# A change to a kernel

A Trainium2 kernel in raw Bass. Each change is traced through the code before it is run; then its result is given, and at the end why.

## The inputs

The reference program's inputs, by name, type and shape:

~~~text
x: float32 [3125, 64]
src: int32 [100000]
dst: int32 [100000]
edge_type_100: int32 [100000]
L0_gnn_W1: float32 [64, 64]
L0_gnn_b1: float32 [64]
L0_gnn_g1: float32 [64]
L0_gnn_be1: float32 [64]
L0_gnn_rm1: float32 [64]
L0_gnn_rv1: float32 [64]
L0_gnn_W2: float32 [64, 64]
L0_gnn_b2: float32 [64]
L0_gnn_g2: float32 [64]
L0_gnn_be2: float32 [64]
L0_gnn_rm2: float32 [64]
L0_gnn_rv2: float32 [64]
L1_gnn_W1: float32 [128, 128]
L1_gnn_b1: float32 [128]
L1_gnn_W2: float32 [128, 64]
L1_gnn_b2: float32 [64]
L2_gnn_init_rel: float32 [100, 64]
L2_gnn_c1_w_in: float32 [64, 128]
L2_gnn_c1_w_out: float32 [64, 128]
L2_gnn_c1_w_loop: float32 [64, 128]
L2_gnn_c1_w_rel: float32 [64, 128]
L2_gnn_c1_loop_rel: float32 [1, 64]
L2_gnn_c1_bias: float32 [128]
L2_gnn_c1_gamma: float32 [128]
L2_gnn_c1_beta: float32 [128]
L2_gnn_c2_w_in: float32 [128, 64]
L2_gnn_c2_w_out: float32 [128, 64]
L2_gnn_c2_w_loop: float32 [128, 64]
L2_gnn_c2_w_rel: float32 [128, 64]
L2_gnn_c2_loop_rel: float32 [1, 128]
L2_gnn_c2_bias: float32 [64]
L2_gnn_c2_gamma: float32 [64]
L2_gnn_c2_beta: float32 [64]
L3_gnn_W: float32 [64, 64]
L3_gnn_b: float32 [64]
L3_gnn_gamma: float32 [64]
L3_gnn_beta: float32 [64]
~~~

## The kernel

This version passes the check below. Parts that the changes do not touch are left out, as marked.

~~~python
from contextlib import ExitStack
import numpy as np
import concourse.bass as bass
from concourse import mybir
F32 = mybir.dt.float32
BF16 = mybir.dt.bfloat16
I32 = mybir.dt.int32
I16 = mybir.dt.int16
ALU = mybir.AluOpType
ACT = mybir.ActivationFunctionType
AX = mybir.AxisListType
P = 128
NODES = 3125
BLOCKS = 25
LO = NODES // BLOCKS
D = 64
EDGES = 100000
HALF = EDGES // 2
HP = P // 2
COLS = -(-HALF // HP)
LAST = HALF - (HP - 1) * COLS
BUCKETS = 2 * BLOCKS
TILES = HALF // P + HALF // P + BUCKETS + 2
GROUP = 4
GROUPS = TILES // GROUP
SLOTS = TILES * P
BANK = 512
BANKS = -(-NODES // BANK)
RELS = 100
# ... lines 30 to 35 stand in the diff
assert TILES % GROUP == 0 and TILES % CH == 0 and STEPS * 2 * SCATTER == COLS
assert HALF // P * 2 + 1 + BUCKETS <= TILES
def dft(d):
    n = np.arange(d)[:, None] * np.arange(d // 2)[None, :] * (2 * np.pi / d)
# ... lines 40 to 68 left out
        self.sem = ctx.enter_context(nc.semaphore(name))
        self.base = 0
class Chain:
    def __init__(self, eng, signal):
        self.eng, self.of, self.n, self.turn = eng, signal, signal.base, 0
    def __call__(self, ins):
        self.n += 1
        ins.then_inc(self.of.sem, 1)
        self.eng.wait_ge(self.of.sem, self.n + self.turn)
# ... lines 78 to 80 left out
    def close(self):
        self.of.base = self.n
def gnn_stack(nc, a, out):
    ctx = ExitStack()
    with ctx:
        used = {}
        def sb(name, shape, dt, c=ctx):
            used[name] = used.get(name, 0) + 1
            if used[name] > 1:
                name = f"{name}_{used[name]}"
            return c.enter_context(nc.sbuf_tensor(name, shape, dt))
        def signal(name):
            return Signal(ctx, nc, name)
        psum = ctx.enter_context(nc.psum_tensor("psum", [P, 8 * BANK], F32))
        load = signal("load")
        store = signal("store")
        vec = signal("vec")
        act_step = signal("act_step")
        pe_step = signal("pe_step")
        pool_step = signal("pool_step")
        passed = signal("passed")
# ... lines 102 to 107 stand in the diff
        loop_d = {d: nc.dram_tensor(f"loop_term{d}", [LO, BLOCKS * d], F32, kind="Internal").ap()
                  for d in (64, 128)}
        cst = sb("cst", [P, 3 * P + 8 + BLOCKS], F32)
        ident, before = cst[:, 0:P], cst[:, P:2 * P]
        iota = cst[:, 2 * P:3 * P]
# ... lines 113 to 115 left out
        lo_s = sb("lo_s", [P, TILES + GROUP], F32)
        gidx_s = sb("gidx_s", [P, TILES + 2 * GROUP], I32)
        bucket_r = sb("bucket_r", [1, GROUP + TILES], I16)
        deg_half = sb("deg_half", [LO, BUCKETS], F32)
        deg_in = sb("deg_in", [LO, BLOCKS], F32)
        ones_f = sb("ones_f", [P, P], F32)
# ... lines 122 to 128 stand in the diff
        rel2 = sb("rel2", [RELS, 2 * D], F32)
        sort = ExitStack()
        with sort:
            src_i = sb("src_i", [P, COLS], I32, sort)
            dst_i = sb("dst_i", [P, COLS], I32, sort)
            typ_i = sb("typ_i", [P, COLS], I32, sort)
            src_f = sb("src_f", [P, COLS], F32, sort)
            key = sb("key", [P, COLS], F32, sort)
            tmp = sb("tmp", [P, COLS], F32, sort)
            run = sb("run", [P, COLS], F32, sort)
            rank = sb("rank", [P, COLS], F32, sort)
            mask = sb("mask", [P, COLS], F32, sort)
            rec = sb("rec", [P, COLS, 4], F32, sort)
            row_i = sb("row_i", [P, COLS], I32, sort)
            cnt = sb("cnt", [P, BLOCKS], F32, sort)
            tot = sb("tot", [P, BLOCKS, 2], F32, sort)
            tot_i = sb("tot_i", [P, BLOCKS, 2], I32, sort)
            nt = sb("nt", [P, BLOCKS, 2], F32, sort)
            incl = sb("incl", [P, BLOCKS, 2], F32, sort)
# ... lines 148 to 153 stand in the diff
            with nc.Block() as block:
# ... lines 155 to 167 stand in the diff
            with nc.Block() as block:
                @block.sync
                def _(sp):
                    sp.dma_start(cst[:], a["const_small"]).then_inc(load.sem, 16)
                    n = 1
                    for t, name in ((src_i, "src"), (dst_i, "dst"), (typ_i, "edge_type_100")):
                        for h in range(2):
                            at = a[name][h * HALF:(h + 1) * HALF]
                            full = at[0:(HP - 1) * COLS].rearrange("(p c) -> p c", c=COLS)
                            rest = at[(HP - 1) * COLS:HALF].rearrange("(p c) -> p c", p=1)
                            sp.dma_start(t[h * HP:h * HP + HP - 1, :], full).then_inc(load.sem, 16)
                            sp.dma_start(t[h * HP + HP - 1:h * HP + HP, 0:LAST], rest).then_inc(load.sem, 16)
                            n += 2
                    sp.dma_start(rec_d[0:SLOTS, :].rearrange("(p t) w -> p (t w)", p=P),
                                 empty[:].rearrange("p t w -> p (t w)")).then_inc(store.sem, 16)
                    sp.wait_ge(load.sem, load.base + 16 * n)
                    sp.wait_ge(store.sem, store.base + 16)
                    load.base += 16 * n
                    store.base += 16
            with nc.Block() as block:
                @block.vector
# ... lines 189 to 201 stand in the diff
                    link(v.tensor_scalar(run[:], tmp[:], 1.0, None, ALU.mult))
                    link(v.tensor_scalar(base[:, 0:1], in_half[1], float(NODES), None, ALU.mult))
                    link(v.tensor_scalar(rec[:, :, 1], run[:], base[:, 0:1], None, ALU.add))
# ... lines 205 to 216 left out
            with nc.Block() as block:
                @block.tensor
                def _(pe):
                    nc.tensor.matmul(psum[:, 0:BLOCKS], before, cnt[:], start=True, stop=True)
                    for h in range(2):
                        last = nc.tensor.matmul(psum[:, BANK * (h + 1):BANK * (h + 1) + BLOCKS],
                                                in_half[h].to_broadcast([P, P]), cnt[:],
                                                start=True, stop=True)
                    last.then_inc(pe_step.sem, 1)
                @block.vector
                def _(dve):
                    link = Chain(dve, vec)
                    v = nc.vector
                    dve.wait_ge(pe_step.sem, pe_step.base + 1)
# ... lines 231 to 236 left out
                    link(v.tensor_copy(nt[:], tot_i[:]))
                    link(v.tensor_scalar(nt[:], nt[:], 1.0, None, ALU.max))
                    flat = nt[:].rearrange("p k h -> p (k h)")
# ... lines 240 to 245 stand in the diff
                    link(v.tensor_scalar(base[:], incl[:, :, 0], in_half[0], float(P), ALU.mult, ALU.mult))
                    link(v.tensor_scalar(base2[:], incl[:, :, 1], in_half[1], float(P), ALU.mult, ALU.mult))
                    link(v.tensor_tensor(base[:], base[:], base2[:], ALU.add))
# ... lines 249 to 271 left out
            with nc.Block() as block:
                @block.vector
                def _(dve):
                    def stage(h, first):
# ... lines 276 to 287 stand in the diff
                        for h in range(2):
                            pool.wait_ge(st_made.sem, k * 4 + 2 * h + 2)
                            pool.sem_inc(passed.sem)
                            for c in range(SCATTER):
                                nc.gpsimd.indirect_dma_start(
                                    rec_d, bass.IndirectOffsetOnAxis(ap=st_row[h][:, c:c + 1], axis=0),
                                    st_rec[h][:, c, :], None).then_inc(st_sent[h].sem, 16)
# ... lines 295 to 308 stand in the diff
                    sp.dma_start(rec_s[:].rearrange("p t w -> p (t w)"),
                                 rec_d[0:SLOTS, :].rearrange("(p t) w -> p (t w)", p=P)).then_inc(load.sem, 16)
                    sp.wait_ge(load.sem, load.base + 16)
                    load.base += 16
            with nc.Block() as block:
                @block.vector
                def _(dve):
# ... lines 316 to 318 left out
                    link(v.memset(lo_s[:], -1.0))
                    link(v.tensor_copy(lo_s[:, 0:TILES], rec_s[:, :, 0]))
                    link(v.memset(gidx_s[:], 0))
# ... lines 322 to 428 stand in the diff
        projected, evacuated = signal("projected"), signal("evacuated")
        with nc.Block() as block:
            @block.vector
            def _(dve):
# ... lines 433 to 454 stand in the diff
            with nc.Block() as block:
                @block.vector
                def _(dve):
                    link = Chain(dve, vec)
                    v = nc.vector
                    link(v.tensor_copy(parts[:, :, 0:D], h))
                    link(v.tensor_tensor(rem[:], h, parts[:, :, 0:D], ALU.subtract))
                    link(v.tensor_copy(parts[:, :, D:2 * D], rem[:]))
                    link(v.tensor_tensor(parts[:, :, 2 * D:3 * D], rem[:], parts[:, :, D:2 * D], ALU.subtract))
                    link.close()
            with nc.Block() as block:
                @block.tensor
                def _(pe):
                    with pe.Fori(0, BLOCKS // BLOCKS5) as i:
                        pe.wait_ge(agg_out.sem, i * BLOCKS5 + agg_out.base)
                        for k in range(BLOCKS5):
                            for s in range(BLOCKS):
                                mm = nc.tensor.matmul(psum[0:LO, k * BANK:k * BANK + 3 * D],
# ... lines 473 to 475 left out
                            mm.then_inc(agg_done.sem, 1)
                @block.vector
                def _(dve):
                    with dve.Fori(0, BLOCKS // BLOCKS5) as i:
                        for k in range(BLOCKS5):
                            dve.wait_ge(agg_done.sem, i * BLOCKS5 + k + 1 + agg_done.base)
                            nc.vector.tensor_reduce(
                                res[:, bass.ds(i * BLOCKS5 + k, 1), :].rearrange("p a f -> p (a f)"),
                                psum[0:LO, k * BANK:k * BANK + 3 * D].rearrange("p (c f) -> p f c", c=3),
                                AX.X, ALU.add).then_inc(agg_out.sem, 1)
                    dve.wait_ge(agg_out.sem, agg_out.base + BLOCKS)
            agg_done.base += BLOCKS
            agg_out.base += BLOCKS
        def project(ins, K, ws, res, M):
            C = len(ins)
            with ExitStack() as c:
                stage = sb("stage", [LO, C, BLOCKS5, K], F32, c)
                turn = sb("turn", [K, BLOCKS5, C * LO], F32, c)
                with nc.Block() as block:
                    @block.scalar
                    def _(act):
                        with act.Fori(0, BLOCKS // BLOCKS5) as i:
                            act.wait_ge(turned.sem, i * BLOCKS5 + turned.base)
                            for n in range(C):
                                nc.scalar.copy(stage[:, n, :, :], ins[n][:, bass.ds(i * BLOCKS5, BLOCKS5), :]).then_inc(staged.sem, 1)
                            for k in range(BLOCKS5):
                                act.wait_ge(turned.sem, i * BLOCKS5 + k + 1 + turned.base)
                                act.wait_ge(projected.sem, i * BLOCKS5 + projected.base)
                                nc.scalar.copy(turn[:, k, :], psum[0:K, k * BANK:k * BANK + C * LO]).then_inc(copied.sem, 1)
                    @block.tensor
                    def _(pe):
                        with pe.Fori(0, BLOCKS // BLOCKS5) as i:
                            pe.wait_ge(staged.sem, i * C + C + staged.base)
                            pe.wait_ge(copied.sem, i * BLOCKS5 + copied.base)
                            pe.sem_inc(passed.sem)
                            for k in range(BLOCKS5):
                                for n in range(C):
                                    mm = nc.tensor.transpose(psum[0:K, k * BANK + n * LO:k * BANK + (n + 1) * LO],
                                                             stage[:, n, k, :], ident[0:LO, 0:LO])
                                mm.then_inc(turned.sem, 1)
                            pe.wait_ge(evacuated.sem, i + evacuated.base)
                            for k in range(BLOCKS5):
                                pe.wait_ge(copied.sem, i * BLOCKS5 + k + 1 + copied.base)
                                for n in range(C):
                                    mm = nc.tensor.matmul(psum[0:LO, 5 * BANK + k * P:5 * BANK + k * P + M],
# ... lines 521 to 524 left out
                    def _(dve):
                        with dve.Fori(0, BLOCKS // BLOCKS5) as i:
                            dve.wait_ge(projected.sem, i * BLOCKS5 + BLOCKS5 + projected.base)
                            nc.vector.tensor_copy(
                                res[:, bass.ds(i * BLOCKS5, BLOCKS5), :],
                                psum[0:LO, 5 * BANK:5 * BANK + BLOCKS5 * P].rearrange("p (k m) -> p k m", m=P)[:, :, 0:M],
                            ).then_inc(evacuated.sem, 1)
                        dve.wait_ge(evacuated.sem, evacuated.base + BLOCKS // BLOCKS5)
# ... lines 533 to 544 left out
                def _(dve):
                    link = Chain(dve, vec)
                    steps(nc.vector, link)
                    link.close()
# ... lines 549 to 551 left out
                def _(act):
                    link = Chain(act, act_step)
                    link(step())
                    link.close()
# ... lines 556 to 558 left out
                def _(sp):
                    for dst, src in pairs:
                        sp.dma_start(dst, src).then_inc(load.sem, 16)
                    sp.wait_ge(load.sem, load.base + 16 * len(pairs))
            load.base += 16 * len(pairs)
        def store_all(pairs):
            with nc.Block() as block:
                @block.sync
                def _(sp):
                    for dst, src in pairs:
                        sp.dma_start(dst, src).then_inc(store.sem, 16)
                    sp.wait_ge(store.sem, store.base + 16 * len(pairs))
# ... lines 571 to 593 left out
        def batch_norm(y, m, gamma, beta):
            with ExitStack() as c:
# ... lines 596 to 598 left out
                def total(src, finish):
                    vector_steps(lambda v, link: link(v.tensor_reduce(part_sum[:], src.rearrange("p b m -> p m b"), AX.X, ALU.add)))
                    with nc.Block() as block:
                        @block.tensor
                        def _(pe):
                            nc.tensor.matmul(psum[0:LO, 0:m], ones_f[0:LO, 0:LO], part_sum[:],
                                             start=True, stop=True).then_inc(pe_step.sem, 1)
                        @block.vector
                        def _(dve):
                            dve.wait_ge(pe_step.sem, pe_step.base + 1)
                            link = Chain(dve, vec)
                            finish(nc.vector, link)
                            link.close()
# ... lines 612 to 619 left out
                def scale(v, link):
                    link(v.tensor_tensor(stat[:], stat[:], gamma, ALU.mult))
                    link(v.tensor_tensor(y, y, over_nodes(stat[:], m), ALU.mult))
# ... lines 623 to 629 stand in the diff
            w = sb("l0_w", [D, 2, D], F32, c)
            load_all([(vs[:, i, :], row(f"L0_gnn_{n}", D)) for i, n in enumerate(vectors)]
                     + [(w[:, i, :], a[f"L0_gnn_W{i + 1}"]) for i in range(2)])
            at = {n: vs[:, i, :] for i, n in enumerate(vectors)}
# ... lines 634 to 692 left out
        RING = 4
# ... lines 694 to 699 left out
        def edge_pass(d, acc, rel_parts):
            W = 3 * d // 2
            RS = 2 * d
# ... lines 703 to 864 left out
                def _(pe):
                    for j, (to, lhs, rhs, turned_) in enumerate(jobs):
                        k, m = to.shape
                        where = psum[0:k, j * BANK:j * BANK + m]
                        mm = nc.tensor.transpose(where, lhs, rhs) if turned_ else \
                            nc.tensor.matmul(where, lhs, rhs, start=True, stop=True)
                        mm.then_inc(pe_step.sem, 1)
                @block.vector
                def _(dve):
                    link = Chain(dve, vec)
                    for j, (to, *_) in enumerate(jobs):
                        k, m = to.shape
                        dve.wait_ge(pe_step.sem, pe_step.base + j + 1)
                        link(nc.vector.tensor_copy(to, psum[0:k, j * BANK:j * BANK + m]))
                    link.close()
            pe_step.base += len(jobs)
        load_all([(rel[:], a["L2_gnn_init_rel"])])
        def comp_layer(c, n, d, m, feats, rel_in, res, rel_next):
            W = 3 * d // 2
# ... lines 884 to 1000 left out
    for name, value in {**inputs, **constants()}.items():
# ... lines 1002 to 1008 left out
~~~

## The check

Each version is built for the chip and then run in the instruction-level simulator with its race detector on. The run must end, and the outputs must be finite and agree with the reference within bounds. A version can fail by a data race, a semaphore race, a deadlock, NaN or inf, wrong values, a read of memory that it has not written, or a refusal by the build. The simulator fills memory that was never written with NaN and refuses most reads of bytes that still belong to an earlier tile.

## Change 1, to the kernel above

~~~diff
--- before.py
+++ after.py
@@ -30,6 +30,9 @@
 CH = 104
 NCH = TILES // CH
 EPS = 1e-5
+QUAD = 4
+VR = 3
+SHIFT = 8
 SCATTER = 23
 STEPS = COLS // (2 * SCATTER)
 BLOCKS5 = 5
@@ -102,6 +105,8 @@
         rec_d = nc.dram_tensor("sorted_edges", [SLOTS + P, 4], F32, kind="Internal").ap()
         typ_d = nc.dram_tensor("sorted_types", [TILES + 2 * GROUP, P], BF16, kind="Internal").ap()
         adj_d = nc.dram_tensor("adj_saved", [LO, BLOCKS * NODES], BF16, kind="Internal").ap()
+        quads_d = nc.dram_tensor("fours", [1, (TILES + QUAD) * 4], I16, kind="Internal").ap()
+        bank_d = nc.dram_tensor("tile_banks", [2, TILES], F32, kind="Internal").ap()
         x_d = nc.dram_tensor("x_saved", [LO, BLOCKS * D], F32, kind="Internal").ap()
         table_d = {d: nc.dram_tensor(f"gather_table{d}", [2 * NODES, d], F32, kind="Internal").ap()
                    for d in (64, 128)}
@@ -122,7 +127,10 @@
         one_col = cst[:, 3 * P + 3:3 * P + 4]
         ones_b = sb("ones_b", [P, 1], BF16)
         first_tile_i = sb("first_tile_i", [1, BUCKETS + 2], I32)
-        x = sb("x", [LO, BLOCKS, D], F32)
+        first_tile_f = sb("first_tile_f", [P, BLOCKS], F32)
+        start_col = sb("start_col", [P, 1], F32)
+        x_room = sb("x", [P, max(BLOCKS * D, 2 * (TILES + QUAD))], F32)
+        x = x_room[0:LO, 0:BLOCKS * D].rearrange("p (s d) -> p s d", s=BLOCKS)
         dinv = sb("dinv", [LO, BLOCKS], F32)
         dinv_half = sb("dinv_half", [LO, BLOCKS, 2], F32)
         rel = sb("rel", [RELS, D], F32)
@@ -148,6 +156,14 @@
             base = sb("base", [P, BLOCKS], F32, sort)
             base2 = sb("base2", [P, BLOCKS], F32, sort)
             empty = sb("empty", [P, TILES, 4], F32, sort)
+            dst_lo = sb("dst_lo", [P, COLS], F32, sort)
+            dst_block = sb("dst_block", [P, COLS], F32, sort)
+            zero_b = sb("zero_b", [P, P], BF16, sort)
+            oh_slo = [sb(f"oh_slo{h}", [P, SCATTER, LO], BF16, sort) for h in range(2)]
+            oh_sbk = [sb(f"oh_sbk{h}", [P, SCATTER, BUCKETS], BF16, sort) for h in range(2)]
+            oh_dlo = [sb(f"oh_dlo{h}", [P, SCATTER, LO], BF16, sort) for h in range(2)]
+            oh_dbk = [sb(f"oh_dbk{h}", [P, SCATTER, BLOCKS], BF16, sort) for h in range(2)]
+            deg_made, deg_used = signal("deg_made"), signal("deg_used")
             st_rec = [sb(f"st_rec{h}", [P, SCATTER, 4], F32, sort) for h in range(2)]
             st_row = [sb(f"st_row{h}", [P, SCATTER], I32, sort) for h in range(2)]
             st_made, st_sent = signal("staged"), [signal(f"sent{h}") for h in range(2)]
@@ -155,13 +171,14 @@
                 @block.vector
                 def _(dve):
                     link = Chain(dve, vec)
-                    for t, v in ((src_i, -1), (dst_i, 0), (typ_i, 0)):
+                    for t, v in ((src_i, -1), (dst_i, -1), (typ_i, 0)):
                         link(nc.vector.memset(t[:], v))
                     link(nc.vector.memset(empty[:, :, 0], -1.0))
                     link(nc.vector.memset(empty[:, :, 1], 0.0))
                     link(nc.vector.memset(empty[:, :, 2], float(P - 1)))
                     link(nc.vector.memset(empty[:, :, 3], 0.0))
                     link(nc.vector.memset(rank[:], 0.0))
+                    link(nc.vector.memset(zero_b[:], 0.0))
                     link(nc.vector.memset(ones_f[:], 1.0))
                     link(nc.vector.memset(ones_b[:], 1.0))
                     link.close()
@@ -189,13 +206,17 @@
                 def _(dve):
                     link = Chain(dve, vec)
                     v = nc.vector
+                    def divide(n, lo, block):
+                        link(v.tensor_scalar(row_i[:], n, 1.0 / BLOCKS, 0.02, ALU.mult, ALU.add))
+                        link(v.tensor_copy(tmp[:], row_i[:]))
+                        link(v.scalar_tensor_tensor(key[:], tmp[:], -float(BLOCKS), n, ALU.mult, ALU.add))
+                        link(v.tensor_scalar(mask[:], key[:], 0.0, None, ALU.is_lt))
+                        link(v.tensor_tensor(lo, tmp[:], mask[:], ALU.subtract))
+                        link(v.scalar_tensor_tensor(block, mask[:], float(BLOCKS), key[:], ALU.mult, ALU.add))
+                    link(v.tensor_copy(src_f[:], dst_i[:]))
+                    divide(src_f[:], dst_lo[:], dst_block[:])
                     link(v.tensor_copy(src_f[:], src_i[:]))
-                    link(v.tensor_scalar(row_i[:], src_f[:], 1.0 / BLOCKS, 0.02, ALU.mult, ALU.add))
-                    link(v.tensor_copy(tmp[:], row_i[:]))
-                    link(v.scalar_tensor_tensor(key[:], tmp[:], -float(BLOCKS), src_f[:], ALU.mult, ALU.add))
-                    link(v.tensor_scalar(mask[:], key[:], 0.0, None, ALU.is_lt))
-                    link(v.tensor_tensor(rec[:, :, 0], tmp[:], mask[:], ALU.subtract))
-                    link(v.scalar_tensor_tensor(run[:], mask[:], float(BLOCKS), key[:], ALU.mult, ALU.add))
+                    divide(src_f[:], rec[:, :, 0], run[:])
                     link(v.tensor_scalar(mask[:], src_f[:], 0.0, None, ALU.is_lt))
                     link(v.scalar_tensor_tensor(key[:], mask[:], 100.0, run[:], ALU.mult, ALU.add))
                     link(v.tensor_copy(tmp[:], dst_i[:]))
@@ -240,6 +261,7 @@
                     link(v.tensor_tensor_scan(incl[:].rearrange("p k h -> p (k h)"), flat, flat,
                                               0.0, ALU.add, ALU.bypass))
                     link(v.tensor_tensor(incl[:], incl[:], nt[:], ALU.subtract))
+                    link(v.tensor_copy(first_tile_f[:], incl[:, :, 0]))
                     link(v.memset(first_tile_i[:], TILES))
                     link(v.tensor_copy(first_tile_i[:, 0:BUCKETS],
                                        incl[0:1].rearrange("p k h -> p (k h)")))
@@ -276,12 +298,44 @@
                         at = bass.ds(first + h * SCATTER, SCATTER)
                         nc.vector.tensor_copy(st_row[h][:], row_i[:, at]).then_inc(st_made.sem, 1)
                         nc.vector.tensor_copy(st_rec[h][:], rec[:, at, :]).then_inc(st_made.sem, 1)
+                    def one_hots(h, first, n):
+                        dve.wait_ge(deg_used.sem, n)
+                        at = bass.ds(first + h * SCATTER, SCATTER)
+                        for to, of, size in ((oh_slo, rec[:, at, 0:1], LO), (oh_sbk, rec[:, at, 3:4], BUCKETS),
+                                             (oh_dlo, dst_lo[:, at].rearrange("p (g a) -> p g a", a=1), LO),
+                                             (oh_dbk, dst_block[:, at].rearrange("p (g a) -> p g a", a=1), BLOCKS)):
+                            ins = nc.vector.tensor_tensor(
+                                to[h][:], iota[:, 0:size].rearrange("p (a l) -> p a l", a=1).to_broadcast([P, SCATTER, size]),
+                                of.to_broadcast([P, SCATTER, size]), ALU.is_equal)
+                        ins.then_inc(deg_made.sem, 1)
+                    dve.sem_inc(deg_used.sem, 2)
                     for h in range(2):
                         stage(h, 0)
+                    for h in range(2):
+                        one_hots(h, 0, h + 1)
                     with dve.Fori(1, STEPS) as k:
                         for h in range(2):
                             dve.wait_ge(st_sent[h].sem, k * (16 * SCATTER))
                             stage(h, k * (2 * SCATTER))
+                            one_hots(h, k * (2 * SCATTER), k * 2 + (h + 1))
+                    dve.wait_ge(deg_used.sem, 2 * STEPS + 2)
+                    nc.vector.tensor_copy(deg_half[:], psum[0:LO, 0:BUCKETS]).then_inc(deg_made.sem, 1)
+                    nc.vector.tensor_copy(deg_in[:], psum[0:LO, BANK:BANK + BLOCKS]).then_inc(deg_made.sem, 1)
+                    dve.wait_ge(deg_made.sem, 2 * STEPS + 2)
+                @block.tensor
+                def _(pe):
+                    for bank, size in ((0, BUCKETS), (1, BLOCKS)):
+                        nc.tensor.matmul(psum[0:LO, bank * BANK:bank * BANK + size], zero_b[:, 0:LO], zero_b[:, 0:size],
+                                         start=True, stop=False, skip_group_check=True)
+                    with pe.Fori(0, STEPS) as k:
+                        for h in range(2):
+                            pe.wait_ge(deg_made.sem, k * 2 + (h + 1))
+                            for c in range(SCATTER):
+                                nc.tensor.matmul(psum[0:LO, 0:BUCKETS], oh_slo[h][:, c, :], oh_sbk[h][:, c, :],
+                                                 start=False, stop=False, skip_group_check=True)
+                                mm = nc.tensor.matmul(psum[0:LO, BANK:BANK + BLOCKS], oh_dlo[h][:, c, :], oh_dbk[h][:, c, :],
+                                                      start=False, stop=False, skip_group_check=True)
+                            mm.then_inc(deg_used.sem, 1)
                 @block.gpsimd
                 def _(pool):
                     with pool.Fori(0, STEPS) as k:
@@ -295,14 +349,17 @@
                     for h in range(2):
                         pool.wait_ge(st_sent[h].sem, 16 * SCATTER * STEPS)
         adj_stack = ExitStack()
-        adj_t = sb("adj", [LO, BLOCKS * NODES], BF16, adj_stack)
-        table = ExitStack()
-        dst_s = sb("dst_s", [P, TILES], F32, table)
+        ROW = TILES + QUAD
+        dst_s = x_room[:, 0:ROW]
+        key_s = x_room[:, ROW:2 * ROW]
         with ExitStack() as t1:
             rec_s = sb("rec_s", [P, TILES, 4], F32, t1)
             m1 = sb("m1", [P, TILES], F32, t1)
+            m2 = sb("m2", [P, TILES], F32, t1)
             typ_t = sb("typ_t", [CH, NCH, P], BF16, t1)
             none_b = sb("none_b", [2 * GROUP, P], BF16, t1)
+            lohi = sb("lohi", [CH, 2, NCH], F32, t1)
+            lohi_i = sb("lohi_i", [CH, 2, NCH], I32, t1)
             with nc.Block() as block:
                 @block.sync
                 def _(sp):
@@ -322,107 +379,233 @@
                     link(v.tensor_copy(gidx_s[:, 0:TILES], rec_s[:, :, 1]))
                     link(v.memset(bucket_r[:], 0))
                     link(v.tensor_copy(bucket_r[:, GROUP:], rec_s[0:1, :, 3]))
-                    link(v.tensor_scalar(m1[:], rec_s[:, :, 1], float(NODES), -float(NODES), ALU.is_ge, ALU.mult))
-                    link(v.tensor_tensor(dst_s[:], rec_s[:, :, 1], m1[:], ALU.add))
+                    link(v.tensor_scalar(m1[:], rec_s[:, :, 1], float(NODES), None, ALU.is_ge))
+                    link(v.memset(dst_s[:], -1.0))
+                    link(v.scalar_tensor_tensor(dst_s[:, 0:TILES], m1[:], -float(NODES), rec_s[:, :, 1], ALU.mult, ALU.add))
+                    link(v.tensor_tensor(m1[:], rec_s[:, :, 3], m1[:], ALU.subtract))
+                    link(v.memset(key_s[:], -1.0))
+                    link(v.scalar_tensor_tensor(key_s[:, 0:TILES], m1[:], LO / 2.0, lo_s[:, 0:TILES], ALU.mult, ALU.add))
+                    link(v.tensor_scalar(m1[:], lo_s[:, 0:TILES], 0.0, None, ALU.is_lt))
+                    link(v.scalar_tensor_tensor(m2[:], m1[:], -9999.0, dst_s[:, 0:TILES], ALU.mult, ALU.add))
+                    link(v.scalar_tensor_tensor(m1[:], m1[:], 9999.0, dst_s[:, 0:TILES], ALU.mult, ALU.add))
+                    link(v.tensor_tensor(first_tile_f[:], first_tile_f[:], ident[:, 0:BLOCKS], ALU.mult))
+                    link(v.tensor_reduce(start_col[:], first_tile_f[:], AX.X, ALU.add))
                     link.close()
             with nc.Block() as block:
                 @block.tensor
                 def _(pe):
                     for c in range(NCH):
-                        nc.tensor.transpose(psum[0:CH, c * BANK:c * BANK + P], rec_s[:, c * CH:(c + 1) * CH, 2],
-                                            ident).then_inc(pe_step.sem, 1)
-                @block.vector
-                def _(dve):
+                        if c > 1:
+                            pe.wait_ge(vec.sem, vec.base + 3 * (c - 1))
+                        for i, of in enumerate((rec_s[:, c * CH:(c + 1) * CH, 2], m1[:, c * CH:(c + 1) * CH],
+                                                m2[:, c * CH:(c + 1) * CH])):
+                            nc.tensor.transpose(psum[0:CH, (3 * (c % 2) + i) * BANK:(3 * (c % 2) + i) * BANK + P], of,
+                                                ident).then_inc(pe_step.sem, 1)
+                @block.vector
+                def _(dve):
+                    v = nc.vector
                     for c in range(NCH):
-                        dve.wait_ge(pe_step.sem, pe_step.base + c + 1)
-                        nc.vector.tensor_copy(typ_t[:, c, :], psum[0:CH, c * BANK:c * BANK + P]).then_inc(vec.sem, 1)
+                        at = [psum[0:CH, (3 * (c % 2) + i) * BANK:(3 * (c % 2) + i) * BANK + P] for i in range(3)]
+                        dve.wait_ge(pe_step.sem, pe_step.base + 3 * c + 3)
+                        v.tensor_copy(typ_t[:, c, :], at[0]).then_inc(vec.sem, 1)
+                        v.tensor_reduce(lohi[:, 0, c:c + 1], at[1], AX.X, ALU.min).then_inc(vec.sem, 1)
+                        v.tensor_reduce(lohi[:, 1, c:c + 1], at[2], AX.X, ALU.max).then_inc(vec.sem, 1)
+                    vec.base += 3 * NCH
+                    dve.wait_ge(vec.sem, vec.base)
+                    link = Chain(dve, vec)
+                    link(v.tensor_scalar(lohi[:, 1, :], lohi[:, 1, :], 0.0, None, ALU.max))
+                    link(v.tensor_tensor(lohi[:, 0, :], lohi[:, 0, :], lohi[:, 1, :], ALU.min))
+                    link(v.tensor_copy(lohi_i[:], lohi[:]))
+                    link(v.tensor_scalar(lohi_i[:], lohi_i[:], 9, None, ALU.arith_shift_right))
+                    link(v.tensor_copy(lohi[:], lohi_i[:]))
+                    link.close()
                 @block.sync
                 def _(sp):
-                    sp.wait_ge(vec.sem, vec.base + NCH)
+                    sp.wait_ge(vec.sem, vec.base)
                     sp.dma_start(typ_d[0:TILES, :].rearrange("(c t) p -> t c p", t=CH),
                                  typ_t[:]).then_inc(store.sem, 16)
                     sp.dma_start(typ_d[TILES:TILES + 2 * GROUP, :], none_b[:]).then_inc(store.sem, 16)
-                    sp.wait_ge(store.sem, store.base + 32)
-            pe_step.base += NCH
-            vec.base += NCH
-            store.base += 32
-        RING = 2
-        with table:
-            with ExitStack() as t2:
-                iota16 = sb("iota16", [P, NODES], I16, t2)
-                oh_dst = sb("oh_dst", [P, RING * NODES], BF16, t2)
-                oh_src = sb("oh_src", [P, RING * P], BF16, t2)
-                zeros = sb("zeros", [P, BANK], BF16, t2)
-                tile_made, tile_done, banks_free = signal("tile_made"), signal("tile_done"), signal("banks_free")
-                with nc.Block() as block:
-                    @block.gpsimd
-                    def _(pool):
-                        nc.gpsimd.iota(iota16[:], pattern=[[1, NODES]], base=0,
-                                       channel_multiplier=0).then_inc(pool_step.sem, 1)
-                        pool.wait_ge(pool_step.sem, pool_step.base + 1)
-                    @block.vector
-                    def _(dve):
-                        link = Chain(dve, vec)
-                        link(nc.vector.memset(zeros[:], 0.0))
-                        link.close()
-                pool_step.base += 1
-                with nc.Block() as block:
-                    @block.vector
-                    def _(dve):
-                        with dve.Fori(0, TILES // RING) as i:
-                            for u in range(RING):
-                                dve.wait_ge(tile_done.sem, i * RING + u + 1)
-                                nc.vector.tensor_scalar(oh_src[:, u * P:u * P + LO], iota16[:, 0:LO],
-                                                        lo_s[:, bass.ds(i * RING + u, 1)], None, ALU.is_equal)
-                                nc.vector.tensor_scalar(oh_dst[:, u * NODES:(u + 1) * NODES], iota16[:],
-                                                        dst_s[:, bass.ds(i * RING + u, 1)], None,
-                                                        ALU.is_equal).then_inc(tile_made.sem, 1)
-                    @block.tensor
-                    def _(pe):
-                        pe.sem_inc(tile_done.sem, RING)
-                        nc.tensor.matmul(psum[0:LO, 7 * BANK:8 * BANK], zeros[:, 0:LO], zeros[:],
-                                         start=True, stop=False, skip_group_check=True)
-                        with pe.Fori(0, BLOCKS) as b:
-                            for bank in range(BANKS):
-                                pe.wait_ge(banks_free.sem, b * BANKS + bank + 1)
-                                nc.tensor.matmul(psum[0:LO, bank * BANK:(bank + 1) * BANK], zeros[:, 0:LO], zeros[:],
-                                                 start=True, stop=False, skip_group_check=True)
-                            for h in range(2):
-                                t0 = pe.value_load(first_tile_i[0:1, bass.ds(b * 2 + h, 1)], min_val=0, max_val=TILES)
-                                t1_ = pe.value_load(first_tile_i[0:1, bass.ds(b * 2 + h + 1, 1)], min_val=0, max_val=TILES)
-                                with pe.Fori(t0, t1_) as t:
-                                    pe.wait_ge(tile_made.sem, t + 1)
-                                    lhs = oh_src[:, bass.ds((t % RING) * P, LO)]
-                                    for bank in range(BANKS):
-                                        w = min(BANK, NODES - bank * BANK)
-                                        nc.tensor.matmul(psum[0:LO, bank * BANK:bank * BANK + w], lhs,
-                                                         oh_dst[:, bass.ds((t % RING) * NODES + bank * BANK, w)],
-                                                         start=False, stop=False, skip_group_check=True)
-                                    nc.tensor.matmul(psum[0:LO, bass.ds(b * 2 + (7 * BANK + h), 1)], lhs, ones_b[:],
-                                                     start=False, stop=False,
-                                                     skip_group_check=True).then_inc(tile_done.sem, 1)
-                    @block.scalar
-                    def _(act):
-                        act.sem_inc(banks_free.sem, BANKS)
-                        with act.Fori(0, BLOCKS) as b:
-                            t1_ = act.value_load(first_tile_i[0:1, bass.ds(b * 2 + 2, 1)], min_val=0, max_val=TILES)
-                            act.wait_ge(tile_done.sem, t1_ + RING)
-                            for bank in range(BANKS):
-                                w = min(BANK, NODES - bank * BANK)
-                                nc.scalar.copy(adj_t[:, bass.ds(b * NODES + bank * BANK, w)],
-                                               psum[0:LO, bank * BANK:bank * BANK + w]).then_inc(banks_free.sem, 1)
-                        act.wait_ge(banks_free.sem, BANKS * (BLOCKS + 1))
-                        nc.scalar.copy(deg_half[:], psum[0:LO, 7 * BANK:7 * BANK + BUCKETS]).then_inc(act_step.sem, 1)
-                        act.wait_ge(act_step.sem, act_step.base + 1)
-                    @block.sync
-                    def _(sp):
-                        with sp.Fori(0, BLOCKS) as b:
-                            sp.wait_ge(banks_free.sem, b * BANKS + 2 * BANKS)
-                            sp.dma_start(adj_d[:, bass.ds(b * NODES, NODES)],
-                                         adj_t[:, bass.ds(b * NODES, NODES)]).then_inc(store.sem, 16)
-                        sp.wait_ge(store.sem, store.base + 16 * BLOCKS)
-                act_step.base += 1
-                store.base += 16 * BLOCKS
+                    for i in range(2):
+                        sp.dma_start(bank_d[i, :].rearrange("(c t) -> t c", t=CH),
+                                     lohi[:, i, :], allow_slow_non_contiguous=True).then_inc(store.sem, 16)
+                    sp.wait_ge(store.sem, store.base + 64)
+                    store.base += 64
+            pe_step.base += 3 * NCH
+        with ExitStack() as t1:
+            def row_of(name, dt=F32):
+                return sb(name, [1, ROW], dt, t1)
+            quads = sb("quads", [1, ROW, 4], I16, t1)
+            tiles_i = sb("tiles_i", [P, TILES], I32, t1)
+            starts = sb("starts", [P, TILES], F32, t1)
+            first, last, same, nth, nth_i, blocked, lead, q_first, q_end, t_a = (
+                row_of(n, I32 if n == "nth_i" else F32) for n in
+                ("first", "last", "same", "nth", "nth_i", "blocked", "lead", "q_first", "q_end", "t_a"))
+            with nc.Block() as block:
+                @block.gpsimd
+                def _(pool):
+                    nc.gpsimd.iota(tiles_i[:], pattern=[[1, TILES]], base=0,
+                                   channel_multiplier=0).then_inc(pool_step.sem, 1)
+                @block.sync
+                def _(sp):
+                    sp.wait_ge(vec.sem, vec.base + 2)
+                    for i, to in enumerate((first, last)):
+                        sp.dma_start(to[:, 0:TILES], bank_d[i:i + 1, :]).then_inc(load.sem, 16)
+                @block.tensor
+                def _(pe):
+                    pe.wait_ge(vec.sem, vec.base + 4)
+                    for i, (a0, a1) in enumerate(((0, BANK), (BANK, TILES))):
+                        nc.tensor.matmul(psum[0:1, a0:a1], ones_f[0:BLOCKS, 0:1], starts[0:BLOCKS, a0:a1],
+                                         start=True, stop=True).then_inc(pe_step.sem, 1)
+                @block.vector
+                def _(dve):
+                    link = Chain(dve, vec)
+                    v = nc.vector
+                    link(v.memset(first[:], 99.0))
+                    link(v.memset(last[:], -99.0))
+                    link(v.memset(same[:], 0.0))
+                    dve.wait_ge(pool_step.sem, pool_step.base + 1)
+                    link(v.tensor_scalar(starts[:], tiles_i[:], start_col[:], None, ALU.is_equal))
+                    dve.wait_ge(pe_step.sem, pe_step.base + 2)
+                    link(v.tensor_scalar(same[:, 0:TILES], psum[0:1, 0:TILES], -1.0, 1.0, ALU.mult, ALU.add))
+                    link(v.tensor_tensor_scan(nth[:], same[:], same[:], 0.0, ALU.mult, ALU.add))
+                    link(v.tensor_copy(nth_i[:], nth[:]))
+                    link(v.tensor_scalar(nth_i[:], nth_i[:], QUAD - 1, None, ALU.bitwise_and))
+                    link(v.tensor_scalar(lead[:], nth_i[:], 0.0, None, ALU.is_equal))
+                    link(v.memset(lead[:, TILES:], 0.0))
+                    dve.wait_ge(load.sem, load.base + 32)
+                    link(v.tensor_copy(q_first[:], first[:]))
+                    link(v.tensor_copy(q_end[:], last[:]))
+                    for k in range(1, QUAD):
+                        n = ROW - k
+                        link(v.tensor_scalar(blocked[:, 0:n], nth[:, k:], float(k), 99.0, ALU.is_lt, ALU.mult))
+                        link(v.tensor_tensor(t_a[:, 0:n], first[:, k:], blocked[:, 0:n], ALU.add))
+                        link(v.tensor_tensor(q_first[:, 0:n], q_first[:, 0:n], t_a[:, 0:n], ALU.min))
+                        link(v.tensor_tensor(t_a[:, 0:n], last[:, k:], blocked[:, 0:n], ALU.subtract))
+                        link(v.tensor_tensor(q_end[:, 0:n], q_end[:, 0:n], t_a[:, 0:n], ALU.max))
+                    link(v.tensor_scalar(q_first[:], q_first[:], float(BANKS - 1), None, ALU.min))
+                    link(v.tensor_scalar(q_end[:], q_end[:], 0.0, 1.0, ALU.max, ALU.add))
+                    link(v.tensor_copy(quads[:, :, 0], q_first[:]))
+                    link(v.tensor_copy(quads[:, :, 1], q_end[:]))
+                    link(v.tensor_tensor(t_a[:], q_end[:], q_first[:], ALU.subtract))
+                    link(v.tensor_tensor(t_a[:], t_a[:], lead[:], ALU.mult))
+                    link(v.tensor_tensor_scan(nth[:], t_a[:], t_a[:], 0.0, ALU.add, ALU.bypass))
+                    link(v.tensor_tensor(nth[:], nth[:], t_a[:], ALU.subtract))
+                    link(v.tensor_tensor(nth[:], nth[:], q_first[:], ALU.subtract))
+                    link(v.tensor_scalar(quads[:, :, 2], nth[:], float(SHIFT), None, ALU.add))
+                    link(v.tensor_tensor_scan(nth[:], lead[:], lead[:], 0.0, ALU.add, ALU.bypass))
+                    link(v.tensor_tensor(quads[:, :, 3], nth[:], lead[:], ALU.subtract))
+                    link.close()
+            pool_step.base += 1
+            load.base += 32
+            pe_step.base += 2
+            with nc.Block() as block:
+                @block.sync
+                def _(sp):
+                    sp.dma_start(quads_d, quads[:].rearrange("p t w -> p (t w)")).then_inc(store.sem, 16)
+                    sp.wait_ge(store.sem, store.base + 16)
+            store.base += 16
+        adj_t = sb("adj", [LO, BLOCKS * NODES], BF16, adj_stack)
+        with ExitStack() as t2:
+            quads = sb("quads", [1, ROW, 4], I16, t2)
+            iota16 = sb("iota16", [P, BANKS * BANK], I16, t2)
+            oh_dst = sb("oh_dst", [P, VR * QUAD * BANK], BF16, t2)
+            oh_src = sb("oh_src", [P, VR * QUAD * P], BF16, t2)
+            zeros = sb("zeros", [P, BANK], BF16, t2)
+            src_made, dst_made, dst_used = signal("src_made"), signal("dst_made"), signal("dst_used")
+            banks_free = signal("banks_free")
+            with nc.Block() as block:
+                @block.gpsimd
+                def _(pool):
+                    nc.gpsimd.iota(iota16[:], pattern=[[1, BANKS * BANK]], base=0,
+                                   channel_multiplier=0).then_inc(pool_step.sem, 1)
+                    pool.wait_ge(pool_step.sem, pool_step.base + 1)
+                @block.vector
+                def _(dve):
+                    link = Chain(dve, vec)
+                    link(nc.vector.memset(zeros[:], 0.0))
+                    link.close()
+                @block.sync
+                def _(sp):
+                    sp.dma_start(quads[:].rearrange("p t w -> p (t w)"), quads_d).then_inc(load.sem, 16)
+                    sp.wait_ge(load.sem, load.base + 16)
+            pool_step.base += 1
+            load.base += 16
+            def block_tiles(eng, b):
+                return [eng.value_load(first_tile_i[0:1, bass.ds(b * 2 + e, 1)], min_val=0, max_val=TILES)
+                        for e in (0, 2)]
+            def four(eng, regs, t):
+                eng.load(regs, quads[0:1, bass.ds(t, 1), :].rearrange("p a w -> p (a w)"))
+                return [eng.snap(r, min_val=lo, max_val=hi) for r, lo, hi in
+                        zip(regs, (0, 1, 0, 0), (BANKS - 1, BANKS, BANKS * TILES, TILES))]
+            with nc.Block() as block:
+                @block.vector
+                def _(dve):
+                    regs = [dve.alloc_register(f"four_v{i}") for i in range(4)]
+                    with dve.Fori(0, BLOCKS) as b:
+                        t0, t1_ = block_tiles(dve, b)
+                        with dve.Fori(t0, t1_, QUAD) as t:
+                            first_bank, end_bank, visits, number = four(dve, regs, t)
+                            dve.wait_ge(dst_used.sem, visits + first_bank + 1)
+                            for k in range(QUAD):
+                                ins = nc.vector.tensor_scalar(
+                                    oh_src[:, bass.ds((number % VR) * (QUAD * P) + k * P, LO)],
+                                    iota16[:, bass.ds(b * LO, LO)], key_s[:, bass.ds(t + k, 1)], None, ALU.is_equal)
+                            ins.then_inc(src_made.sem, 1)
+                            with dve.Fori(first_bank, end_bank) as bank:
+                                v = dve.snap(visits + bank, min_val=0, max_val=BANKS * TILES)
+                                dve.wait_ge(dst_used.sem, v + 1)
+                                for k in range(QUAD):
+                                    ins = nc.vector.tensor_scalar(
+                                        oh_dst[:, bass.ds((v % VR) * (QUAD * BANK) + k * BANK, BANK)],
+                                        iota16[:, bass.ds(bank * BANK, BANK)], dst_s[:, bass.ds(t + k, 1)],
+                                        None, ALU.is_equal)
+                                ins.then_inc(dst_made.sem, 1)
+                @block.tensor
+                def _(pe):
+                    regs = [pe.alloc_register(f"four_p{i}") for i in range(4)]
+                    pe.sem_inc(dst_made.sem, SHIFT)
+                    pe.sem_inc(dst_used.sem, SHIFT + VR)
+                    with pe.Fori(0, BLOCKS) as b:
+                        t0, t1_ = block_tiles(pe, b)
+                        for bank in range(BANKS):
+                            pe.wait_ge(banks_free.sem, b * BANKS + bank + 1)
+                            nc.tensor.matmul(psum[0:LO, bank * BANK:(bank + 1) * BANK], zeros[:, 0:LO], zeros[:],
+                                             start=True, stop=False, skip_group_check=True)
+                        with pe.Fori(t0, t1_, QUAD) as t:
+                            first_bank, end_bank, visits, number = four(pe, regs, t)
+                            pe.wait_ge(src_made.sem, number + 1)
+                            pe.sem_inc(passed.sem)
+                            with pe.Fori(first_bank, end_bank) as bank:
+                                v = pe.snap(visits + bank, min_val=0, max_val=BANKS * TILES)
+                                pe.wait_ge(dst_made.sem, v + 1)
+                                for k in range(QUAD):
+                                    mm = nc.tensor.matmul(
+                                        psum[0:LO, bass.ds(bank * BANK, BANK)],
+                                        oh_src[:, bass.ds((number % VR) * (QUAD * P) + k * P, LO)],
+                                        oh_dst[:, bass.ds((v % VR) * (QUAD * BANK) + k * BANK, BANK)],
+                                        start=False, stop=False, skip_group_check=True)
+                                mm.then_inc(dst_used.sem, 1)
+                @block.scalar
+                def _(act):
+                    act.sem_inc(banks_free.sem, BANKS)
+                    regs = [act.alloc_register(f"four_a{i}") for i in range(4)]
+                    with act.Fori(0, BLOCKS) as b:
+                        t1_ = act.value_load(first_tile_i[0:1, bass.ds(b * 2 + 2, 1)], min_val=0, max_val=TILES)
+                        first_bank, _, visits, _ = four(act, regs, t1_)
+                        act.wait_ge(dst_used.sem, visits + first_bank + VR)
+                        for bank in range(BANKS):
+                            w = min(BANK, NODES - bank * BANK)
+                            nc.scalar.copy(adj_t[:, bass.ds(b * NODES + bank * BANK, w)],
+                                           psum[0:LO, bank * BANK:bank * BANK + w]).then_inc(banks_free.sem, 1)
+                    act.wait_ge(banks_free.sem, BANKS * (BLOCKS + 1))
+                @block.sync
+                def _(sp):
+                    with sp.Fori(0, BLOCKS) as b:
+                        sp.wait_ge(banks_free.sem, b * BANKS + 2 * BANKS)
+                        sp.dma_start(adj_d[:, bass.ds(b * NODES, NODES)],
+                                     adj_t[:, bass.ds(b * NODES, NODES)]).then_inc(store.sem, 16)
+                    sp.wait_ge(store.sem, store.base + 16 * BLOCKS)
+            store.base += 16 * BLOCKS
         adj = adj_t[:].rearrange("p (s l h) -> p s h l", s=BLOCKS, h=BLOCKS)
         agg_done, agg_out = signal("agg_done"), signal("agg_out")
         staged, turned, copied = signal("dense_staged"), signal("turned"), signal("copied")
@@ -433,22 +616,6 @@
                 for s in (agg_out, turned, copied, projected, evacuated):
                     dve.sem_inc(s.sem)
                     s.base = 1
-        def degrees_in():
-            with nc.Block() as block:
-                @block.tensor
-                def _(pe):
-                    with pe.Fori(0, BLOCKS) as d:
-                        for s in range(BLOCKS):
-                            mm = nc.tensor.matmul(psum[0:LO, bass.ds(d, 1)], adj[:, s, bass.ds(d, 1), :].rearrange("p a l -> p (a l)"),
-                                                  ones_b[0:LO, :], start=(s == 0), stop=(s == BLOCKS - 1))
-                        mm.then_inc(agg_done.sem, 1)
-                @block.vector
-                def _(dve):
-                    dve.wait_ge(agg_done.sem, agg_done.base + BLOCKS)
-                    link = Chain(dve, vec)
-                    link(nc.vector.tensor_copy(deg_in[:], psum[0:LO, 0:BLOCKS]))
-                    link.close()
-            agg_done.base += BLOCKS
         def aggregate(c, h, res):
             parts = sb("agg_parts", [LO, BLOCKS, 3 * D], BF16, c)
             rem = sb("agg_rem", [LO, BLOCKS, D], F32, c)
@@ -623,7 +790,6 @@
                     link(v.tensor_tensor(y, y, over_nodes(beta, m), ALU.add))
                 vector_steps(scale)
         load_all([(x[:].rearrange("p b f -> p (b f)"), a["x"].rearrange("(p b) f -> p (b f)", b=BLOCKS))])
-        degrees_in()
         with ExitStack() as c:
             vectors = ["b1", "g1", "be1", "rm1", "rv1", "b2", "g2", "be2", "rm2", "rv2"]
             vs = sb("l0_vectors", [LO, len(vectors), D], F32, c)
~~~

### Trace

1. Hunks, in order.
- Constants `QUAD=4`, `VR=3`, `SHIFT=8`.
- DRAM scratch `quads_d`, `bank_d`.
- New `first_tile_f`, `start_col`. `x` becomes a view of `x_room`.
- Sort buffers `dst_lo`, `dst_block`, `zero_b` and four pairs of one-hots, with signals `deg_made` and `deg_used`.
- `dst_i` is filled with -1, and `zero_b` is cleared.
- `divide` runs for dst and src, and `first_tile_f` is copied.
- The scatter block gains DVE one-hots and PE matmuls into banks 0 and 1.
- `dst_s` and `key_s` live in `x_room`. Per-tile min and max go through PE banks 0-5 to `bank_d`.
- A new block builds `quads`.
- The adjacency build now goes by groups of four tiles and bank visits.
- `degrees_in` is removed.

2. Constants. TILES = 390+390+50+2 = 832, ROW = 836, COLS = 782, STEPS = 17, NCH = 8, BANKS = 7. `x_room` has max(1600, 1672) = 1672 columns, so both 836-column views fit. x is first written by `load_all`, after the last read of `dst_s`, with block ends between.

3. `divide`. Do the two calls clobber each other? The first ends in `dst_lo` and `dst_block`; the second reuses `row_i`, `tmp`, `key` and `mask`, each link waited. For n = -1: -0.04+0.02 rounds to 0, key = -1, mask = 1, lo = -1, block = 24. A lo of -1 matches no iota value, so padded edges add nothing to either degree. `tmp` is then rewritten from `dst_i`. The lines that choose the row of a padded edge are left out.

4. Degree ring.
- DVE gives `deg_used` 2. Trip 0 waits for 1 and 2, which its own increment meets, since PE cannot add before `deg_made` reaches 1.
- At k=1, h=0 the wait is 3, one PE pass, the one that read slot 0.
- At k=16, h=1 the wait is 34, so 32 passes: passes 0..31, and pass 31 is k=15, h=1, the last user of slot 1.
- PE waits for k*2+h+1. Only the fourth one-hot increments, but VectorE is strict FIFO, so the first three have landed.
- The tail waits for 36 = 34+2, copies, then waits for `deg_made` 36 = 34+2.

5. Degree PSUM. Each bank gets one `start=True` zero matmul over 125 partitions, and every later matmul has `start=False`. Banks 0 and 1 hold one group each. `deg_in[l, d]` counts dst = 25l+d; the old one read `adj[:, s, d, :]` with l along the output, the same layout. `deg_half` is lo by bucket, as before.

6. Removed waits. `degrees_in` took `agg_done` to 25 and raised its base by 25. Both go, so `aggregate` starts at 0 and base 0. `act_step` loses its increment and its base addition together.

7. `key_s`. (bucket - half) * 62.5 + lo = 125*block + lo. A free slot has lo -1 and bucket 0, so its key is -1. The tail columns 832..835 are -1 from the memset. `m1` and `m2` turn free slots into +9999 and -9999. An all-free tile gives max 0 after the clamp and min 0.

8. Transposes. c=2 reuses banks 0-2 and waits for vec+3, the three reads of c=0. c=7 waits for vec+18, the reads up to c=5, the last user of banks 3-5. DVE waits for 3c+3. Does the base move under a wait? PE's body stands first with the old base; the vector body adds 24 and closes after five links; SP's body comes last and waits for the closed value. This holds if bodies are traced in written order, which the older `load.base +=` inside a body also suits. SP issues four DMAs and waits for 64.

9. `bank_d`. `"(c t) -> t c"` puts column c, partition t at 104c+t, the tile that was transposed. The source is `[104, 8]`, the same shape. Every element of `bank_d` is written before the next block reads it.

10. `quads` block.
- SP waits for vec+2, after the memsets of `first` and `last`, and then fills 832 columns.
- PE waits for vec+4, which is `starts`. `start_col` on partitions 0..24 is each block's first tile; the sum over 25 partitions is 1 at starts.
- Outputs 0:512 and 512:832 each stay in one bank.
- The scan gives state*same + same: 0 at a start, then 1, 2, 3. The tail is 0.
- `lead` marks nth & 3 == 0 and is 0 in the tail.
- For k = 1..3, a tile with nth < k belongs to a new block and is masked by 99.
- The bitwise instruction acts on int32 in place, and the shift does too; both are raw-bit operations.

11. Bounds of the records. Tail entry 832: q_first = min(99, 6) = 6, q_end = 1, width times lead = 0. So visits = V-6+8, where V is the total, and nothing is negative. With at most about 230 leads of up to 7 banks, V stays near 1600, well inside int16.

12. Visit ring. Write V for the visits before a group.
- `dst_used` starts at 11. DVE waits for V+9, so PE has done V-2 visits. Source slot `number % 3` was last read by group number-3. The two groups since have at least one visit each, so that group ended by V-2.
- Visit i has v = i+8. DVE waits for i+9, so i-2 visits are done, and visit i-3 has left slot v % 3.
- PE waits for `dst_made` i+9, of which 8 are its own, so i+1 are made.
- First group: V=0, DVE needs 9 and 11 are there.
- Could a DVE increment of `dst_made` come before PE's 8? DVE first waits for `dst_used`, which PE raises after `dst_made`.

13. Block end. ScalarE reads the record at the next block's start: visits + first + 3 = V+11, so all V visits are done. At t1 = 832: (V-6+8)+6+3 = V+11 as well. PE cannot raise `dst_used` further before `banks_free` lets it zero the next block. A bank without a visit was zeroed before the last visit, and matmuls complete in program order, so the copy reads finished zeros.

14. A group that runs past t1. With 5 tiles the second group takes three tiles of the next block. Their keys lie outside `b*LO` to `b*LO+124`, so `oh_src` is zero for them and they add nothing. The next block counts them from its own lead. The largest t+k is 834, inside 836. `Fori` with step 4 and an end off the grid must stop by comparison; the printed lines do not show that.

15. Space in t2. adj is 156250. Persistent printed buffers come to about 18.9 KB. t2 holds quads 6688, iota16 7168, `oh_dst` 12288, `oh_src` 3072, zeros 1024 = 30240. The total is about 205.4 KB against about 212,800 bytes, more than 5 KiB free. Later phases grow by about 400 bytes; their total cannot be formed. The sort stage adds about 36 KB with adj not yet there.

16. Operands. PSUM is read by VectorE and ScalarE only. The int16 iota with an fp32 `[P, 1]` scalar is the form used before. Nested register loops and `% 3` are the builder's risk.

17. Weighing. No race, short count or unwritten read was found. The riskiest new access is the reuse of `oh_src` slots, closed by `dve.wait_ge(dst_used.sem, visits + first_bank + 1)` together with at least one visit per group. What remains is space in later phases and the builder's treatment of stepped loops. The forecast is a pass.

Verdict before the run: it passes the check (chance of passing: 77 in 100).

### Result

The version was refused by the build.

~~~text
loaded_wait: it waits on a semaphore against a value that is loaded from memory and that nothing bounds; a chip waits for ever on a negative one: load it with value_load(min_val=, max_val=), which asserts them, or wait against max(value, 0): ['Activation_tmp_1433', 'DVE_tmp_1085', 'DVE_tmp_1155', 'PE_tmp_1309', 'PE_tmp_1320']
~~~

## Trying a fix

The message names five waits whose count comes from memory without an asserted bound. The printed code has five such waits: on ScalarE `visits + first_bank + VR`; on VectorE `visits + first_bank + 1` and `v + 1`; on TensorE `number + 1` and `v + 1`. All their values come through `four`, where `eng.load` fills registers and `eng.snap(r, min_val=lo, max_val=hi)` only declares a range. The arithmetic keeps the records non-negative, but nothing in the program asserts it. The waits that use `t1_` from `value_load` are not listed. A repair can assert the ranges where the records are loaded. Doing so in `four` covers all five waits and the bank loops, whereas a clamp would be needed at each wait. The registers allocated for `eng.load` then have no use.

~~~diff
--- before.py
+++ after.py
@@ -534,16 +534,14 @@
                 return [eng.value_load(first_tile_i[0:1, bass.ds(b * 2 + e, 1)], min_val=0, max_val=TILES)
                         for e in (0, 2)]
-            def four(eng, regs, t):
-                eng.load(regs, quads[0:1, bass.ds(t, 1), :].rearrange("p a w -> p (a w)"))
-                return [eng.snap(r, min_val=lo, max_val=hi) for r, lo, hi in
-                        zip(regs, (0, 1, 0, 0), (BANKS - 1, BANKS, BANKS * TILES, TILES))]
-            with nc.Block() as block:
-                @block.vector
-                def _(dve):
-                    regs = [dve.alloc_register(f"four_v{i}") for i in range(4)]
+            def four(eng, t):
+                return [eng.value_load(quads[0:1, bass.ds(t, 1), i], min_val=lo, max_val=hi) for i, (lo, hi) in
+                        enumerate(zip((0, 1, 0, 0), (BANKS - 1, BANKS, BANKS * TILES, TILES)))]
+            with nc.Block() as block:
+                @block.vector
+                def _(dve):
                     with dve.Fori(0, BLOCKS) as b:
                         t0, t1_ = block_tiles(dve, b)
                         with dve.Fori(t0, t1_, QUAD) as t:
-                            first_bank, end_bank, visits, number = four(dve, regs, t)
+                            first_bank, end_bank, visits, number = four(dve, t)
                             dve.wait_ge(dst_used.sem, visits + first_bank + 1)
                             for k in range(QUAD):
@@ -563,5 +561,4 @@
                 @block.tensor
                 def _(pe):
-                    regs = [pe.alloc_register(f"four_p{i}") for i in range(4)]
                     pe.sem_inc(dst_made.sem, SHIFT)
                     pe.sem_inc(dst_used.sem, SHIFT + VR)
@@ -573,5 +570,5 @@
                                              start=True, stop=False, skip_group_check=True)
                         with pe.Fori(t0, t1_, QUAD) as t:
-                            first_bank, end_bank, visits, number = four(pe, regs, t)
+                            first_bank, end_bank, visits, number = four(pe, t)
                             pe.wait_ge(src_made.sem, number + 1)
                             pe.sem_inc(passed.sem)
@@ -589,8 +586,7 @@
                 def _(act):
                     act.sem_inc(banks_free.sem, BANKS)
-                    regs = [act.alloc_register(f"four_a{i}") for i in range(4)]
                     with act.Fori(0, BLOCKS) as b:
                         t1_ = act.value_load(first_tile_i[0:1, bass.ds(b * 2 + 2, 1)], min_val=0, max_val=TILES)
-                        first_bank, _, visits, _ = four(act, regs, t1_)
+                        first_bank, _, visits, _ = four(act, t1_)
                         act.wait_ge(dst_used.sem, visits + first_bank + VR)
                         for bank in range(BANKS):
~~~

Each record field now carries an asserted range, so all five waits rest on bounded values. The asserts should hold: first bank 0 to 6, end 1 to 7, visits at least 2, number at most 832, and the entry at 832 also fits. SBUF use and semaphore counts stay the same. The new risks are `value_load` on a single int16 element, register demand in the nested loops, and a later fault that the refusal hid. A pass is more likely than not. Chance of passing: 74 in 100.

The patched version passed the check.

The pass confirms that `value_load` accepts single int16 elements and that the asserted ranges satisfy the build. The patched version was not run on a chip. For the check the patch cures the fault and keeps the whole change, at the price of four loads per record in place of one. One sentence of the cause is false: "The waits that use `t1_` from `value_load` are not listed". In this version no printed wait has `t1_` as an operand; it only limits loops and indexes `quads`.

## Why change 1 failed

The rule comes from the build's message: a semaphore wait may not compare against a value loaded from memory unless something bounds it, and a range declared in `snap` is not accepted as a bound. Before the change, `wait_ge(tile_done.sem, t1_ + RING)` took its operand from `value_load(..., min_val=0, max_val=TILES)`, and `wait_ge(tile_made.sem, t + 1)` used the index of a loop between two such values.

On a chip. The build refuses this version, so no program exists and nothing reaches a chip.

The trace in hindsight. Steps 11 and 16 missed it. Step 11 said "nothing is negative" and "well inside int16", which settles the run-time values but not what the build accepts as a bound. Step 16 called "Nested register loops and `% 3`" the builder's risk and did not examine how the wait operands get their bounds.

The printed code showed the contrast: `block_tiles` uses `value_load` with `min_val=0`, while `four` used plain `eng.load` followed by `snap`. Step 17 named a wait fed by `four` as the line that closes the riskiest access, without asking where its operand came from.

The ring and block-end counts of steps 12 and 13 hold, and the patched version passed with them unchanged. Step 17's list of what remained, space and stepped loops, was incomplete, and its forecast of a pass was wrong.

To carry over. When a change makes a wait depend on a number loaded from memory, check that the number is bounded in a form the build accepts, for example by `value_load` with `min_val=` and `max_val=`, or by `max(value, 0)` in the wait, the two that the message names. A range given only to `snap` after a plain `load` was not accepted. Showing that the stored values are non-negative does not answer this build check.
